# Cross-attention stream: reordered prologue and epilogue (first key tile and first units, last two units) across the tensor, scalar and vector queues

A Trainium2 kernel in raw Bass, reviewed for correctness before it was run.

## The reference

~~~python
import numpy as np
import jax
import jax.numpy as jnp
def _softmax(x, axis=-1):
    return jax.nn.softmax(x, axis=axis)
def _gelu(x):
    return jax.nn.gelu(x, approximate=True)
def _silu(x):
    return jax.nn.silu(x)
def _sigmoid(x):
    return jax.nn.sigmoid(x)
def _layernorm(x, axis=-1, eps=1e-05):
    m = jnp.mean(x, axis=axis, keepdims=True)
    v = jnp.var(x, axis=axis, keepdims=True)
    return (x - m) / jnp.sqrt(v + eps)
def _scatter_add(tgt, idx, src, axis=0):
    return tgt.at[idx].add(src)
def _segment_sum(src, seg, n):
    return jax.ops.segment_sum(src, seg, n)
kernel_name = 'mk_perceiver_d1_seqx_r2_522e7c'
def setup_inputs(seed: int=0):
    np.random.seed(seed)
    _w = jnp.asarray
    def _rec_inputs():
        import jax
        import jax.numpy as jnp
        _rk = jax.random.key(seed)
        x = -0.0002928 + 1 * jax.random.normal(jax.random.fold_in(_rk, 1), (1, 256, 512), jnp.float32)
        _lenS = 256 - jax.random.randint(jax.random.fold_in(_rk, 7), (1,), 0, max(1, 256 // 4) + 1, jnp.int32)
        _lenS2 = 25088 - jax.random.randint(jax.random.fold_in(_rk, 8), (1,), 0, max(1, 25088 // 4) + 1, jnp.int32)
        _ctx_1024P = jax.random.normal(jax.random.fold_in(_rk, 11), (1, 16, 512), jnp.float32)
        _ctx_1024c = jax.random.dirichlet(jax.random.fold_in(_rk, 511), 0.3 * jnp.ones((16,), jnp.float32), (1, 25088))
        _ctx_1024t = jnp.einsum('bsk,bkd->bsd', _ctx_1024c, _ctx_1024P)
        _ctx_1024t = _ctx_1024t * jax.lax.rsqrt(jnp.mean(jnp.square(_ctx_1024t)) + 1e-12) * 0.953939
        ctx_1024 = -1.39393e-06 + 0.999914 * (_ctx_1024t + 0.3 * jax.random.normal(jax.random.fold_in(_rk, 611), (1, 25088, 512), jnp.float32))
        return (x, ctx_1024)
    x, ctx_1024 = _rec_inputs()
    def _L0_xattn_setup():
        import jax, jax.numpy as jnp
        import numpy as np
        NUM_HEADS = 16
        EPS = 1e-05
        def _layernorm(x, gamma, beta):
            mu = jnp.mean(x, axis=-1, keepdims=True)
            var = jnp.var(x, axis=-1, keepdims=True)
            return (x - mu) * jax.lax.rsqrt(var + EPS) * gamma + beta
        key = jax.random.key(seed)
        ks = jax.random.split(key, 10)
        B, L, C = (1, 2048, 512)
        D = C // NUM_HEADS
        s = 0.02
        return {'q': jax.random.normal(ks[0], (B, L, C), dtype=jnp.float32), 'k': jax.random.normal(ks[1], (B, L, C), dtype=jnp.float32), 'v': jax.random.normal(ks[2], (B, L, C), dtype=jnp.float32), 'Wq': jax.random.normal(ks[3], (C, C), dtype=jnp.float32) * s, 'Wk': jax.random.normal(ks[4], (C, C), dtype=jnp.float32) * s, 'Wv': jax.random.normal(ks[5], (C, C), dtype=jnp.float32) * s, 'gq': jnp.ones((D,), jnp.float32), 'bq': jnp.zeros((D,), jnp.float32), 'gk': jnp.ones((D,), jnp.float32), 'bk': jnp.zeros((D,), jnp.float32), 'Wp': jax.random.normal(ks[6], (C, C), dtype=jnp.float32) * s, 'bp': jnp.zeros((C,), jnp.float32)}
    _L0_xattn_all = _L0_xattn_setup()
    _L0_xattn_in = {k: v for k, v in _L0_xattn_all.items() if k in ('Wq', 'Wk', 'Wv', 'gq', 'bq', 'gk', 'bk', 'Wp', 'bp')}
    del _L0_xattn_all
    def _L0_attn_setup():
        import jax, jax.numpy as jnp
        import numpy as np
        B, L, E, H = (1, 2048, 512, 16)
        D = E // H
        EPS = 1e-06
        key = jax.random.key(seed)
        k1, k2, k3 = jax.random.split(key, 3)
        x = jax.random.normal(k1, (B, L, E), dtype=jnp.float32)
        qkv_w = jax.random.normal(k2, (E, 3 * E), dtype=jnp.float32) / np.sqrt(E)
        qkv_b = jnp.zeros((3 * E,), dtype=jnp.float32)
        out_w = jax.random.normal(k3, (E, E), dtype=jnp.float32) / np.sqrt(E)
        out_b = jnp.zeros((E,), dtype=jnp.float32)
        return {'x': x, 'qkv_w': qkv_w, 'qkv_b': qkv_b, 'out_w': out_w, 'out_b': out_b}
    _L0_attn_all = _L0_attn_setup()
    _L0_attn_in = {k: v for k, v in _L0_attn_all.items() if k in ('qkv_w', 'qkv_b', 'out_w', 'out_b')}
    del _L0_attn_all
    def _L0_ffn_setup():
        import jax, jax.numpy as jnp
        import numpy as np
        B, S, H, F, E, K = (2, 1024, 512, 2048, 8, 2)
        def _ln(x, g, b, eps=1e-05):
            m = jnp.mean(x, axis=-1, keepdims=True)
            v = jnp.var(x, axis=-1, keepdims=True)
            return (x - m) / jnp.sqrt(v + eps) * g + b
        def _gelu(x):
            return jax.nn.gelu(x, approximate=False)
        key = jax.random.key(seed)
        ks = jax.random.split(key, 12)
        F2 = F // 2
        return {'hidden_states': jax.random.normal(ks[0], (B, S, H), jnp.float32), 'ln_g': jnp.ones((H,), jnp.float32), 'ln_b': jnp.zeros((H,), jnp.float32), 'router_w': jax.random.normal(ks[1], (H, E), jnp.float32) * 0.01, 'up_W': jax.random.normal(ks[2], (E, H, F), jnp.float32) * 0.02, 'up_b': jnp.zeros((E, F), jnp.float32), 'down_W': jax.random.normal(ks[3], (E, F, H), jnp.float32) * 0.02, 'down_b': jnp.zeros((E, H), jnp.float32), 'spec0_W': jax.random.normal(ks[4], (2, F, F), jnp.float32) * 0.02, 'spec0_b': jnp.zeros((2, F), jnp.float32), 'ln0_g': jnp.ones((2, F), jnp.float32), 'ln0_b': jnp.zeros((2, F), jnp.float32), 'spec1a_W': jax.random.normal(ks[5], (2, F, F2), jnp.float32) * 0.02, 'spec1a_b': jnp.zeros((2, F2), jnp.float32), 'spec1b_W': jax.random.normal(ks[6], (2, F2, F), jnp.float32) * 0.02, 'spec1b_b': jnp.zeros((2, F), jnp.float32), 'ln1_g': jnp.ones((2, F), jnp.float32), 'ln1_b': jnp.zeros((2, F), jnp.float32), 'spec2_W': jax.random.normal(ks[7], (2, F, F), jnp.float32) * 0.02, 'spec2_b': jnp.zeros((2, F), jnp.float32)}
    _L0_ffn_all = _L0_ffn_setup()
    _L0_ffn_in = {k: v for k, v in _L0_ffn_all.items() if k in ('ln_g', 'ln_b', 'router_w', 'up_W', 'up_b', 'down_W', 'down_b', 'spec0_W', 'spec0_b', 'ln0_g', 'ln0_b', 'spec1a_W', 'spec1a_b', 'spec1b_W', 'spec1b_b', 'ln1_g', 'ln1_b', 'spec2_W', 'spec2_b')}
    del _L0_ffn_all
    return {'x': x, 'ctx_1024': ctx_1024, 'L0_xattn_Wq': _L0_xattn_in['Wq'], 'L0_xattn_Wk': _L0_xattn_in['Wk'], 'L0_xattn_Wv': _L0_xattn_in['Wv'], 'L0_xattn_gq': _L0_xattn_in['gq'], 'L0_xattn_bq': _L0_xattn_in['bq'], 'L0_xattn_gk': _L0_xattn_in['gk'], 'L0_xattn_bk': _L0_xattn_in['bk'], 'L0_xattn_Wp': _L0_xattn_in['Wp'], 'L0_xattn_bp': _L0_xattn_in['bp'], 'L0_attn_qkv_w': _L0_attn_in['qkv_w'], 'L0_attn_qkv_b': _L0_attn_in['qkv_b'], 'L0_attn_out_w': _L0_attn_in['out_w'], 'L0_attn_out_b': _L0_attn_in['out_b'], 'L0_ffn_ln_g': _L0_ffn_in['ln_g'], 'L0_ffn_ln_b': _L0_ffn_in['ln_b'], 'L0_ffn_router_w': _L0_ffn_in['router_w'], 'L0_ffn_up_W': _L0_ffn_in['up_W'], 'L0_ffn_up_b': _L0_ffn_in['up_b'], 'L0_ffn_down_W': _L0_ffn_in['down_W'], 'L0_ffn_down_b': _L0_ffn_in['down_b'], 'L0_ffn_spec0_W': _L0_ffn_in['spec0_W'], 'L0_ffn_spec0_b': _L0_ffn_in['spec0_b'], 'L0_ffn_ln0_g': _L0_ffn_in['ln0_g'], 'L0_ffn_ln0_b': _L0_ffn_in['ln0_b'], 'L0_ffn_spec1a_W': _L0_ffn_in['spec1a_W'], 'L0_ffn_spec1a_b': _L0_ffn_in['spec1a_b'], 'L0_ffn_spec1b_W': _L0_ffn_in['spec1b_W'], 'L0_ffn_spec1b_b': _L0_ffn_in['spec1b_b'], 'L0_ffn_ln1_g': _L0_ffn_in['ln1_g'], 'L0_ffn_ln1_b': _L0_ffn_in['ln1_b'], 'L0_ffn_spec2_W': _L0_ffn_in['spec2_W'], 'L0_ffn_spec2_b': _L0_ffn_in['spec2_b']}
def reference(x, ctx_1024, L0_xattn_Wq, L0_xattn_Wk, L0_xattn_Wv, L0_xattn_gq, L0_xattn_bq, L0_xattn_gk, L0_xattn_bk, L0_xattn_Wp, L0_xattn_bp, L0_attn_qkv_w, L0_attn_qkv_b, L0_attn_out_w, L0_attn_out_b, L0_ffn_ln_g, L0_ffn_ln_b, L0_ffn_router_w, L0_ffn_up_W, L0_ffn_up_b, L0_ffn_down_W, L0_ffn_down_b, L0_ffn_spec0_W, L0_ffn_spec0_b, L0_ffn_ln0_g, L0_ffn_ln0_b, L0_ffn_spec1a_W, L0_ffn_spec1a_b, L0_ffn_spec1b_W, L0_ffn_spec1b_b, L0_ffn_ln1_g, L0_ffn_ln1_b, L0_ffn_spec2_W, L0_ffn_spec2_b):
    import jax
    import jax.numpy as jnp
    def _L0_xattn_ref(q, k, v, Wq, Wk, Wv, gq, bq, gk, bk, Wp, bp):
        import jax, jax.numpy as jnp
        import numpy as np
        NUM_HEADS = 16
        EPS = 1e-05
        def _layernorm(x, gamma, beta):
            mu = jnp.mean(x, axis=-1, keepdims=True)
            var = jnp.var(x, axis=-1, keepdims=True)
            return (x - mu) * jax.lax.rsqrt(var + EPS) * gamma + beta
        B, Lq, C = q.shape
        Lk = k.shape[1]
        H = NUM_HEADS
        D = C // H
        scale = D ** (-0.5)
        qh = (q @ Wq.T).reshape(B, Lq, H, D).transpose(0, 2, 1, 3)
        kh = (k @ Wk.T).reshape(B, Lk, H, D).transpose(0, 2, 1, 3)
        vh = (v @ Wv.T).reshape(B, Lk, H, D).transpose(0, 2, 1, 3)
        qh = _layernorm(qh, gq, bq) * scale
        kh = _layernorm(kh, gk, bk)
        attn = jax.nn.sigmoid(jnp.einsum('bhqd,bhkd->bhqk', qh, kh))
        x = jnp.einsum('bhqk,bhkd->bhqd', attn, vh)
        x = x.transpose(0, 2, 1, 3).reshape(B, Lq, C)
        return x @ Wp.T + bp
    def _L0_attn_ref(x, qkv_w, qkv_b, out_w, out_b):
        import jax, jax.numpy as jnp
        import numpy as np
        B, L, E, H = (1, 2048, 512, 16)
        D = E // H
        EPS = 1e-06
        b, l, e = x.shape
        qkv = x @ qkv_w + qkv_b
        q, k, v = jnp.split(qkv, 3, axis=-1)
        q = q.reshape(b, l, H, D).transpose(0, 2, 1, 3)
        k = k.reshape(b, l, H, D).transpose(0, 2, 1, 3)
        v = v.reshape(b, l, H, D).transpose(0, 2, 1, 3)
        q_prime = jax.nn.elu(q) + 1.0
        k_prime = jax.nn.elu(k) + 1.0
        kv_prod = jnp.einsum('bhld,bhle->bhlde', k_prime, v)
        kv_cumsum = jnp.cumsum(kv_prod, axis=2)
        context = jnp.einsum('bhld,bhlde->bhle', q_prime, kv_cumsum)
        k_cumsum = jnp.cumsum(k_prime, axis=2)
        norm = jnp.einsum('bhld,bhld->bhl', q_prime, k_cumsum)
        output = context / (norm[..., None] + EPS)
        output = output.transpose(0, 2, 1, 3).reshape(b, l, e)
        return output @ out_w + out_b
    def _L0_ffn_ref(hidden_states, ln_g, ln_b, router_w, up_W, up_b, down_W, down_b, spec0_W, spec0_b, ln0_g, ln0_b, spec1a_W, spec1a_b, spec1b_W, spec1b_b, ln1_g, ln1_b, spec2_W, spec2_b):
        import jax, jax.numpy as jnp
        import numpy as np
        B, S, H, F, E, K = (2, 1024, 512, 2048, 8, 2)
        def _ln(x, g, b, eps=1e-05):
            m = jnp.mean(x, axis=-1, keepdims=True)
            v = jnp.var(x, axis=-1, keepdims=True)
            return (x - m) / jnp.sqrt(v + eps) * g + b
        def _gelu(x):
            return jax.nn.gelu(x, approximate=False)
        b, s, h = hidden_states.shape
        x = hidden_states.reshape(-1, h)
        nx = _ln(x, ln_g, ln_b)
        logits = nx @ router_w
        probs = jax.nn.softmax(logits, axis=-1)
        _, idx = jax.lax.top_k(probs, K)
        mask = jnp.sum(jax.nn.one_hot(idx, probs.shape[-1], dtype=probs.dtype), axis=1)
        w = probs * mask
        w = w / jnp.sum(w, axis=-1, keepdims=True)
        h1 = _gelu(jnp.einsum('th,ehf->etf', nx, up_W) + up_b[:, None, :])
        i0 = jnp.array([0, 4])
        i1 = jnp.array([1, 5])
        i2 = jnp.array([2, 6])
        s0 = _gelu(_ln(jnp.einsum('etf,efg->etg', h1[i0], spec0_W) + spec0_b[:, None, :], ln0_g[:, None, :], ln0_b[:, None, :]))
        t1 = _gelu(jnp.einsum('etf,efg->etg', h1[i1], spec1a_W) + spec1a_b[:, None, :])
        s1 = _ln(jnp.einsum('etg,egf->etf', t1, spec1b_W) + spec1b_b[:, None, :], ln1_g[:, None, :], ln1_b[:, None, :])
        s2 = _gelu(jnp.einsum('etf,efg->etg', h1[i2], spec2_W) + spec2_b[:, None, :])
        h2 = h1.at[i0].set(s0).at[i1].set(s1).at[i2].set(s2)
        out_e = jnp.einsum('etf,efh->eth', h2, down_W) + down_b[:, None, :]
        y = jnp.einsum('eth,te->th', out_e, w) + x
        return y.reshape(hidden_states.shape)
    x = x + _L0_xattn_ref(_layernorm(x, axis=-1), ctx_1024, ctx_1024, L0_xattn_Wq, L0_xattn_Wk, L0_xattn_Wv, L0_xattn_gq, L0_xattn_bq, L0_xattn_gk, L0_xattn_bk, L0_xattn_Wp, L0_xattn_bp)
    x = x + _L0_attn_ref(_layernorm(x, axis=-1), L0_attn_qkv_w, L0_attn_qkv_b, L0_attn_out_w, L0_attn_out_b)
    x = x + _L0_ffn_ref(_layernorm(x, axis=-1), L0_ffn_ln_g, L0_ffn_ln_b, L0_ffn_router_w, L0_ffn_up_W, L0_ffn_up_b, L0_ffn_down_W, L0_ffn_down_b, L0_ffn_spec0_W, L0_ffn_spec0_b, L0_ffn_ln0_g, L0_ffn_ln0_b, L0_ffn_spec1a_W, L0_ffn_spec1a_b, L0_ffn_spec1b_W, L0_ffn_spec1b_b, L0_ffn_ln1_g, L0_ffn_ln1_b, L0_ffn_spec2_W, L0_ffn_spec2_b)
    return x
_drawn_inputs = setup_inputs
def setup_inputs(seed=0):
    import zlib
    import numpy as np
    out = dict(_drawn_inputs(seed))
    spreads = {'L0_xattn_gq': (1.0, 0.2),
     'L0_xattn_bq': (0.0, 0.39),
     'L0_xattn_gk': (1.0, 0.2),
     'L0_xattn_bk': (0.0, 0.1),
     'L0_xattn_bp': (0.0, 0.8),
     'L0_attn_qkv_b': (0.0, 0.8),
     'L0_attn_out_b': (0.0, 0.8),
     'L0_ffn_ln_g': (1.0, 0.6),
     'L0_ffn_ln_b': (0.0, 0.8),
     'L0_ffn_up_b': (0.0, 0.8),
     'L0_ffn_down_b': (0.0, 0.8),
     'L0_ffn_spec0_b': (0.0, 0.1),
     'L0_ffn_ln0_g': (1.0, 0.2),
     'L0_ffn_ln0_b': (0.0, 0.1),
     'L0_ffn_spec1a_b': (0.0, 0.8),
     'L0_ffn_spec1b_b': (0.0, 0.8),
     'L0_ffn_ln1_g': (1.0, 0.6),
     'L0_ffn_ln1_b': (0.0, 0.8),
     'L0_ffn_spec2_b': (0.0, 0.8)}
    factors = {'L0_attn_qkv_w': 8.0,
     'L0_attn_out_w': 8.0,
     'L0_ffn_router_w': 8.0,
     'L0_ffn_up_W': 8.0,
     'L0_ffn_down_W': 8.0,
     'L0_ffn_spec1a_W': 8.0,
     'L0_ffn_spec1b_W': 8.0,
     'L0_ffn_spec2_W': 8.0}
    for name, (base, spread) in spreads.items():
        noise = np.random.default_rng([zlib.crc32(name.encode()), seed]).standard_normal(out[name].shape)
        drawn = base * np.exp(spread * noise) if base else spread * noise
        out[name] = jnp.asarray(drawn.astype(out[name].dtype))
    for name, factor in factors.items():
        out[name] = (out[name] * factor).astype(out[name].dtype)
    return out
~~~

## The kernel before

This version passed the check below.

Parts that the change does not touch are left out, as marked.

~~~python
from contextlib import ExitStack
import concourse.bass as bass
from concourse import mybir
TOK, C, H, D = 256, 512, 16, 32
NK = 25088
P = 128
TT, CT = TOK // P, C // P
KT = NK // P
HG = P // D
DR = D - 1
CR = H * DR
NG = H // HG
F, E, HALVES = 2048, 8, 2
FT = F // P
UNIT = 3
Q, K, V = 0, 1, 2
CHUNK = 2048
WR = 4
RAW = 2
LAYERS = [
    ("up0", "gelu", 4, "xn", "h1", 0),
    ("up1", "gelu", 4, "xn", "h2", 1),
# ... lines 23 to 33 left out
OUT_TILES = {"up0": 16, "up1": 16, "up2": 16, "up3": 16, "spec0": 16, "spec1a": 8, "spec1b": 16,
             "spec2": 16, "down0": 0, "down1": 0, "down2": 0, "down3": 0}
DOWNS = [name for name, kind, *_ in LAYERS if kind == "down"]
NORMS = ["spec0", "spec1b"]
NORM_OUT = {"spec0": "h2", "spec1b": "h1"}
APPLY_IN = {"spec1b": "spec0", "down2": "spec1b"}
LAST_READER = {"up0": ("down1", 1), "up1": ("down3", 1), "spec1a": ("spec0", 0), "norm spec0": ("spec1a", 0),
               "up2": ("spec1b", 0), "spec2": ("down0", 0), "norm spec1b": ("spec2", 0), "up3": ("down2", 0)}
STEPS = {
# ... lines 43 to 47 left out
SPREAD = 1.0 / (D - D ** 0.5)
def layer_chunks(name, kt):
    return (E // HALVES) if name.startswith("down") else OUT_TILES[name] * kt * P // CHUNK
ROOT_STEPS = 4
ROOT_OPS = 3 + 3 * ROOT_STEPS
CHUNKS = {n: layer_chunks(n, kt) for n, _, kt, *_ in LAYERS}
CHUNKS_HALF = sum(CHUNKS.values())
TILES_HALF = sum(OUT_TILES.values())
EARLY = {n: max(0, OUT_TILES[n] - CHUNKS[n]) for n in CHUNKS}
EARLY_HALF = sum(EARLY.values())
CHUNK_BASE, FILL_BASE, EARLY_BASE, STAGE_BASE = {}, {}, {}, {}
# ... lines 59 to 66 left out
SOURCE = {"spec0": "up0", "spec1a": "up1", "spec1b": "spec1a", "spec2": "up2",
          "down0": "spec0", "down1": "spec1b", "down2": "spec2", "down3": "up3"}
COLS, BIAS_COLS = {}, 0
# ... lines 70 to 73 left out
BIAS = {"up0": ("up_b", 0), "up1": ("up_b", 1), "up2": ("up_b", 2), "up3": ("up_b", 3),
        "spec0": ("spec0_b", 0), "spec1a": ("spec1a_b", 0), "spec1b": ("spec1b_b", 0),
        "spec2": ("spec2_b", 0)}
def perceiver_block(nc, a, out, NKT=KT):
    f32, f32r = mybir.dt.float32, mybir.dt.float32r
    ALU, ACT, AX = mybir.AluOpType, mybir.ActivationFunctionType, mybir.AxisListType.X
    last_unit = (NKT - 1) // UNIT
    life = ExitStack()
    with life:
        def sb(name, shape, dt=f32, scope=life):
            return scope.enter_context(nc.sbuf_tensor(name, shape, dt))
        def ps(name, shape, scope):
            return scope.enter_context(nc.psum_tensor(name, shape, f32))
        def sem(name):
            return life.enter_context(nc.semaphore(name))
# ... lines 89 to 217 left out
        k_dram = [nc.dram_tensor(f"k_dram{i}", (P, HG, C // HG), f32).ap() for i in range(2)]
# ... lines 219 to 248 left out
        def times(it, per, more):
            return per * it + more if isinstance(it, int) else it * per + more
        def tile_of(it, r, more=0):
            return times(it, 2 * UNIT, r + more)
        def unit_of(it, u, more=0):
# ... lines 254 to 287 left out
        def _(sp):
            for name, dst in (("x", x), ("wq", wq), ("wk", wk), ("wv", wv), ("head_cols", head_cols)):
                sp.dma_start(dst[:], a[name]).then_inc(once(name + "_in"), 16)
            def load_ctx(it, r):
                wait(sp, ctx_lo_made, tile_of(it, r, -2))
                t = tile_of(it, r)
                tile = a["ctx"][t] if isinstance(t, int) else \
# ... lines 295 to 302 left out
            def put_keys(it, r):
                sp.wait_ge(k_blocked, tile_of(it, r, 1))
                for b in range(HG):
                    sp.dma_start(k_dram[r % 2][:, b].rearrange("(q d) n -> d q n", q=HG),
                                 k_blocks[r % 2][b * D:(b + 1) * D]).then_inc(k_put[r % 2], 16)
            def get_keys(it, r):
                sp.wait_ge(k_put[r % 2], moved(it, r, HG))
                sp.dma_start(k_rows[r % 2][:], k_dram[r % 2])\
                    .then_inc(k_moved[r % 2], 16)
            def step(it, r, more=True):
                put_keys(it, r)
                if more:
# ... lines 315 to 320 left out
            for r in range(18):
                step(0, r)
                if r == 2:
                    sp.wait_ge(once("q_parts_made"), 1)
                if r >= 2:
                    weight_part(r - 2)
            with sp.Fori(3, NKT // 6) as it:
                for r in range(6):
                    step(it, r)
            for r in range(NKT // 6 * 6, NKT):
                step(0, r, more=(r + 3 < NKT))
            sp.wait_ge(attended_high, last_unit + 1)
            sp.dma_start(w_raw[1][:], a["w"][1]).then_inc(w_in[1], 16)
            with sp.Fori(1, HALVES * CHUNKS_HALF // RAW) as it:
                for i in range(RAW):
                    sp.wait_ge(w_lo_made, it * RAW + (i - RAW + 1))
# ... lines 337 to 343 left out
        def _(pool):
# ... lines 345 to 379 left out
            def low_part(it, r):
                pool.wait_ge(ctx_hi_made, tile_of(it, r, 1))
                wait(pool, v_made, tile_of(it, r, -1))
                g.tensor_tensor(ctx_lo[r % 2][:], raw[r % 3][:], ctx_hi[r % 2][:].bitcast(f32),
                                ALU.subtract).then_inc(ctx_lo_made, 1)
            def deviation(it, r):
                pool.wait_ge(k_sum_made, tile_of(it, r, 1))
                g.tensor_tensor(k_var[:, 1], k_var[:, 0], k_eps[:].to_broadcast([P, H]), ALU.add)\
                    .then_inc(k_var_made, 1)
                pool.wait_ge(k_var_made, tile_of(it, r, 1))
                wait(pool, k_normed, tile_of(it, r))
                g.tensor_tensor(k_var[:, 2], k_var[:, 1], neg_half[:].to_broadcast([P, H]), ALU.pow)\
                    .then_inc(k_dev_made, 1)
            def step(it, r, last=False):
                if not last:
                    low_part(it, r + 1)
                deviation(it, r)
# ... lines 397 to 403 left out
            for r in range(1, 6):
                step(0, r)
            with pool.Fori(1, NKT // 6) as it:
                for r in range(6):
                    step(it, r)
            for r in range(NKT // 6 * 6, NKT):
                step(0, r, last=(r == NKT - 1))
            pool.wait_ge(once("xn_made"), TT)
            pool.wait_ge(once("bias_rows_in"), 16)
            g.tensor_tensor(x[:], x[:], repeat(rows[:, 0], TT), ALU.add).then_inc(once("x_offset"), 1)
            pool.wait_ge(summed_low, last_unit + 1)
            pool.wait_ge(summed_high, last_unit + 1)
            link(g.memset(causal[:], 1.0))
            link(g.affine_select(out=causal[:], in_=causal[:], compare_op=ALU.is_ge, fill=0.0, base=0,
                                 pattern=[[1, P]], channel_multiplier=-1))
            g.memset(ones[:], 1.0).then_inc(once("mid_consts"), 1)
            def half_deviations(tag, first, n):
                for i in range(TT):
                    pool.wait_ge(once(tag + "_var"), i + 1)
                    cols = slice(first + n * i, first + n * (i + 1))
                    g.tensor_tensor(stat[:, 2, cols], stat[:, 3, cols], neg_half[:].to_broadcast([P, n]),
                                    ALU.pow).then_inc(once(tag + "_dev"), 1)
            half_deviations("x1", 0, 1)
            pool.wait_ge(once("x1n_made"), TT)
            g.tensor_tensor(x[:], x[:], repeat(rows[:, 1], TT), ALU.add).then_inc(once("x1_offset"), 1)
            pool.wait_ge(once("x2_made"), 1)
            link(g.memset(mean_w[:], 1.0 / F))
            link(g.memset(lower[:], 1.0))
            g.affine_select(out=lower[:], in_=lower[:], compare_op=ALU.is_ge, fill=0.0, base=-1,
                            pattern=[[1, E], [-1, E]], channel_multiplier=0)\
                .then_inc(once("router_consts"), 1)
            half_deviations("x2", 4, 2)
        @block.scalar
        def _(act):
            s = nc.scalar
            def sigmoid(it, u, run):
                act.wait_ge(s_made, runs_of(it, u, run + 1))
                if run == 0:
                    wait(act, attended_first, unit_of(it, u))
                else:
                    wait(act, attended_high, unit_of(it, u))
                s.activation(probs[run][:], s_ps[:], ACT.Sigmoid).then_inc(probs_made, 1)
            def square(it, r):
                act.wait_ge(k_made, tile_of(it, r, 1))
                wait(act, k_sum_made, tile_of(it, r))
                s.activation(k_sq[:].rearrange("p h d -> p (h d)"), kv_ps[:, 0, 0:CR], ACT.Square,
                             scale=float(D) ** -0.5).then_inc(k_sq_made, 1)
                wait(act, k_normed, tile_of(it, r))
                s.activation(k_c[:].rearrange("p h d -> p (h d)"), kv_ps[:, 0, 0:CR], ACT.Copy)\
                    .then_inc(k_kept, 1)
            def unit(it, u):
                sigmoid(it, u, 0)
                sigmoid(it, u, 1)
                square(it, UNIT * u + 1)
                sigmoid(it, u, 2)
                square(it, UNIT * u + 2)
                sigmoid(it, u, 3)
                square(it, UNIT * u + 3)
            def wk_part(c):
                return s_ps[:, c].rearrange("p j t -> p (j t)")[:, 0:CR]
            for c in range(CT):
                act.wait_ge(once("wk_centred"), c + 1)
                s.activation(wk_hi[:, c], wk_part(c), ACT.Copy).then_inc(once("wk_high"), 1)
                if c == 1:
                    act.wait_ge(once("wv_in"), 16)
                    s.activation(wv_hi[:], wv[:], ACT.Copy).then_inc(once("wv_high"), 1)
            square(0, 0)
            for i in range(TT):
                act.wait_ge(once("q_turned"), i + 1)
                s.activation(q_t[:, :, i * P:(i + 1) * P], q_turned_in[i], ACT.Copy)\
                    .then_inc(once("q_t_made"), 1)
            square(0, 1)
            square(0, 2)
            act.wait_ge(s_made, 1)
            s.activation(probs[0][:], s_ps[:], ACT.Sigmoid).then_inc(probs_made, 1)
            square(0, UNIT)
            act.wait_ge(s_made, 2)
            s.activation(probs[1][:, 0:4], s_ps[:, 0:4], ACT.Sigmoid).then_inc(probs_made, 1)
            with act.Fori(0, (last_unit - 1) // 2) as it:
                unit(it, 1)
                unit(it, 2)
            for run in range(4):
                sigmoid(0, last_unit, run)
            act.wait_ge(attended_high, last_unit + 1)
            def high(half, q, base, i):
                act.wait_ge(w_in[i % RAW], at(half, 8 * CHUNKS_HALF, q, 32, 8 * base + 16 * (i // 2 + 1)))
                act.wait_ge(w_used, at(half, CHUNKS_HALF, q, 4, base + i + 1))
                s.activation(w_hi[i][:], w_raw[i % RAW][:], ACT.Copy).then_inc(w_hi_made, 1)
            high(0, 0, 0, 0)
            high(0, 0, 0, 1)
            for i in range(TT):
                act.wait_ge(once("x1n_turned"), i + 1)
                s.activation(mid_t[:, 2:4, i * P:(i + 1) * P],
                             mid_ps[:, x1_bank[i][1], 0:2 * P].rearrange("p (c t) -> p c t", c=2),
                             ACT.Copy).then_inc(once("x1_t_high"), 1)
            def exponential(i, which):
                act.wait_ge(once("qk_min_made"), 2 * i + (1 if which == K else 2))
                part = qk_min[:, i, which * C:(which + 1) * C]
                s.activation(part, part, ACT.Exp).then_inc(once("qk_exp"), 1)
# ... lines 503 to 523 left out
            for j in range(2):
                act.wait_ge(once("later_values"), j + 1)
                s.activation(mid_t[:, 2 * j:2 * j + 2, P:TOK],
                             mid_ps[:, later_values_bank[j], 0:TOK].rearrange("p (c t) -> p c t", c=2),
# ... lines 528 to 536 left out
            def column(key, half, q, per_q, more):
                first, per = COLS[key]
                i = at(half, per, q, per_q, first + more)
                return vec[:, i:i + 1] if isinstance(i, int) else vec[:, bass.ds(i, 1)]
            def wait_free(half, writer):
# ... lines 542 to 563 left out
            for half in range(HALVES):
                for name, kind, kt, src, dst, e in LAYERS:
# ... lines 566 to 571 left out
                    for q in quads(act, name, kt):
                        for i in range(4):
                            for n in spread_tiles(name, q, i):
                                apply(half, APPLY_IN[name], n)
                            for j in range(per):
# ... lines 577 to 585 left out
                                if kind == "gelu":
                                    act.wait_ge(h_made, at(half, TILES_HALF, q, 4 * per,
                                                           STAGE_BASE[name] + n + 1))
                                    ins = s.activation(stage[slot][:], f_ps[:, slot, 0:TOK], ACT.Gelu, bias=bias)
                                    if not vector_high(name, n):
                                        ins = s.activation(one(hid[dst][0], q * (4 * per) + n),
                                                           f_ps[:, slot, 0:TOK], ACT.Gelu, bias=bias)
                                    ins.then_inc(f_read, 1)
                                else:
                                    if name in APPLY_IN:
                                        act.wait_ge(applied, half * (2 * FT) + (q * (4 * per) + n + 1))
                                    s.activation(one(pre, q * (4 * per) + n), f_ps[:, slot, 0:TOK],
                                                 ACT.Identity, bias=bias).then_inc(f_read, 1)
                            if not (half == HALVES - 1 and name == LAYERS[-1][0]):
                                high(half, q, CHUNK_BASE[name] + 4, i)
                            step, norm = hook(name, q, i)
                            if step == "squares":
                                squares(half, norm)
        @block.vector
        def _(dve):
# ... lines 606 to 644 left out
            def high_part(it, r):
                if isinstance(it, int) and 2 * UNIT * it + r >= NKT:
                    return
                dve.wait_ge(raw_in[r % 3], times(it, 32, 16 * (r // 3 + 1)))
                wait(dve, v_made, tile_of(it, r, -1))
                v.tensor_copy(ctx_hi[r % 2][:], raw[r % 3][:]).then_inc(ctx_hi_made, 1)
            def split_keys(it, r):
                dve.wait_ge(k_moved[r % 2], moved(it, r))
                if not isinstance(it, int) or r >= UNIT:
                    u, place = (r - 1) // UNIT, (r - 1) % UNIT
                    dve.wait_ge(s_made, runs_of(it, u, place + 2))
                hi, lo = (k[r % 3][:].rearrange("p g (b k) -> p b g k", b=HG) for k in (kt_hi, kt_lo))
                rows_ = k_rows[r % 2][:].rearrange("p b (g k) -> p b g k", g=NG)
                v.tensor_copy(hi, rows_).then_inc(kt_hi_made, 1)
                dve.wait_ge(kt_hi_made, tile_of(it, r, 1))
                v.tensor_tensor(lo, rows_, hi.bitcast(f32), ALU.subtract).then_inc(kt_lo_made, 1)
            def copy_values(it, r):
                dve.wait_ge(v_made, tile_of(it, r, 1))
                if not isinstance(it, int) or r >= 2 * UNIT:
                    dve.wait_ge(attended_high, unit_of(it, (r - 1) // UNIT, 0))
                v.tensor_copy(v_sb[r % 6][:], kv_ps[:, 1]).then_inc(v_copied, 1)
            def sum_squares(it, r):
                dve.wait_ge(k_sq_made, tile_of(it, r, 1))
                v.tensor_reduce(k_var[:, 0], k_sq[:], AX, ALU.add).then_inc(k_sum_made, 1)
            def normalise(it, r):
                dve.wait_ge(k_kept, tile_of(it, r, 1))
                dve.wait_ge(k_dev_made, tile_of(it, r, 1))
                wait(dve, k_blocked, tile_of(it, r))
                v.tensor_tensor(k_n[:, :, 0:DR], k_c[:], per_row(k_var[:, 2], DR), ALU.mult)\
                    .then_inc(k_normed, 1)
                dve.wait_ge(k_normed, tile_of(it, r, 1))
                wait(dve, kt_lo_made, tile_of(it, r, -1))
                v.transpose(k_blocks[r % 2][:].rearrange("p q (g k) -> p q g k", g=NG),
                            k_n[:].rearrange("p (g q) d -> p q g d", g=NG)).then_inc(k_blocked, 1)
            def sum_outputs(it, u, first=False):
                for half, attended, summed in ((0, attended_low, summed_low), (1, attended_high, summed_high)):
                    part = slice(2 * half, 2 * half + 2)
                    dve.wait_ge(attended, unit_of(it, u, 1))
                    if first:
                        v.tensor_copy(o_sum[:, part], o_ps[:, part]).then_inc(summed, 1)
                    else:
                        dve.wait_ge(summed, unit_of(it, u))
                        v.tensor_tensor(o_sum[:, part], o_sum[:, part], o_ps[:, part], ALU.add).then_inc(summed, 1)
            def step(it, r, split=True):
                high_part(it, r + 1)
                sum_squares(it, r)
                copy_values(it, r)
                normalise(it, r)
                if split:
                    split_keys(it, r - 1)
            def unit(it, u, first=False):
                sum_outputs(it, u - 1, first)
                split_keys(it, UNIT * u)
                step(it, UNIT * u + 1, split=False)
                step(it, UNIT * u + 2)
                step(it, UNIT * u + 3)
            dve.wait_ge(once("consts"), 1)
            dve.wait_ge(once("x_in"), 16)
            layernorm_rows(xn, x, "x")
            dve.wait_ge(once("xn_turned"), TT)
            v.tensor_copy(x_t[:], x_turned_in).then_inc(once("x_t_made"), 1)
            dve.wait_ge(once("own_head_made"), 1)
            dve.wait_ge(once("head_cols_in"), 16)
            gq, bq, gk, bk = (head_cols[:, i:i + 1] for i in range(4))
            link(v.tensor_scalar(key_map[:, :, 0:DR], basis[:].rearrange("p (b d) -> p b d", b=HG), gk, None, ALU.mult))
            link(v.tensor_scalar(key_map[:, :, DR], own_head[:], bk, None, ALU.mult))
            link(v.tensor_scalar(query_map[:], key_map[:], gq, float(D) ** -0.5, ALU.mult, ALU.mult))
            v.tensor_scalar(shift_in[:], bq, float(D) ** -0.5, None, ALU.mult).then_inc(once("maps_made"), 1)
            def wk_low(c):
                dve.wait_ge(once("wk_high"), c + 1)
                v.tensor_tensor(wk_lo[:, c], s_ps[:, c].rearrange("p j t -> p (j t)")[:, 0:CR],
                                wk_hi[:, c].bitcast(f32), ALU.subtract).then_inc(once("wk_split"), 1)
            wk_low(0)
# ... lines 718 to 728 left out
            query_moments(1)
            query_rows(0)
            sum_squares(0, 0)
            query_rows(1)
            copy_values(0, 0)
            high_part(0, 2)
            normalise(0, 0)
            sum_squares(0, 1)
            copy_values(0, 1)
            dve.wait_ge(once("shift_copied"), 1)
            dve.wait_ge(once("q_based"), 1)
            link(v.tensor_scalar(q_hi[:], q_based, shift[:], None, ALU.add))
            v.scalar_tensor_tensor(q_lo[:], q_based, shift[:], q_hi[:].bitcast(f32), ALU.add, ALU.subtract)\
                .then_inc(once("q_parts_made"), 1)
            normalise(0, 1)
            split_keys(0, 0)
            for r in range(2, UNIT + 1):
                step(0, r)
            unit(0, 1, first=True)
            unit(0, 2)
            with dve.Fori(0, (last_unit - 5) // 2) as it:
                unit(it, 3)
                unit(it, 4)
            unit(0, last_unit - 2)
            unit(0, last_unit - 1)
            sum_outputs(0, last_unit - 1)
            split_keys(0, NKT - 1)
            sum_outputs(0, last_unit)
            dve.wait_ge(once("x_offset"), 1)
            def normalised_rows(i):
                dve.wait_ge(once("x1_dev"), i + 1)
                v.tensor_scalar(xn[:, i], x[:, i], row_mean[:, i, 0:1], stat[:, 2, i:i + 1],
                                ALU.subtract, ALU.mult).then_inc(once("x1n_made"), 1)
            for i in range(TT):
                dve.wait_ge(once("cross_made"), i + 1)
                link(v.tensor_tensor(x[:, i], x[:, i], mid_ps[:, cross_bank[i]], ALU.add))
                if i == 1:
                    normalised_rows(0)
                link(v.bn_stats(row_stat[:, i], x[:, i]))
                link(v.bn_aggr(row_mean[:, i], row_stat[:, i]))
                v.tensor_scalar(stat[:, 3, i:i + 1], row_mean[:, i, 1:2], 1e-5, None, ALU.add)\
                    .then_inc(once("x1_var"), 1)
            normalised_rows(1)
            for i in range(TT):
                dve.wait_ge(once("x1n_turned"), i + 1)
                v.tensor_copy(mid_t[:, 0:2, i * P:(i + 1) * P],
# ... lines 775 to 886 left out
            def low_applied(half, norm, n):
# ... lines 888 to 891 left out
                v.tensor_tensor(lo, stage[n % 4][:], hi.bitcast(f32), ALU.subtract).then_inc(h_made, 1)
            def normalisation(half, step, norm):
                k0 = NORMS.index(norm) if norm else 0
                var, root, scratch = moment[:, 1], moment[:, 2], moment[:, 3]
# ... lines 896 to 958 left out
            for half in range(HALVES):
                for name, kind, kt, src, dst, e in LAYERS:
# ... lines 961 to 966 left out
                    for q in quads(dve, name, kt):
                        for i in range(4):
# ... lines 969 to 975 left out
                            if kind == "down" and i == 3:
                                for t in range(TT):
                                    add_expert(half, name, e, t)
                            if not (half == HALVES - 1 and name == LAYERS[-1][0]):
                                low(half, q, CHUNK_BASE[name] + 4, i)
                            normalisation(half, *hook(name, q, i))
# ... lines 982 to 986 left out
        def _(pe):
# ... lines 988 to 997 left out
            for c in range(CT):
                for b in range(CT):
                    dst = s_ps[:, c].rearrange("p j t -> p (j t)")[:, b * HG * DR:(b + 1) * HG * DR]
                    ins = t.matmul(dst, wk[:, b, c * P:(c + 1) * P], basis[:], start=True, stop=True)
                ins.then_inc(once("wk_centred"), 1)
            pe.wait_ge(once("maps_made"), 1)
            t.matmul(kv_ps[:, 0, 0:1], key_map[:].rearrange("p h d -> p (h d)"), shift_in[:], start=True, stop=True)\
                .then_inc(once("shift_made"), 1)
            pe.wait_ge(once("x_t_made"), 1)
# ... lines 1007 to 1013 left out
            def project(it, r, which, c, n):
# ... lines 1015 to 1019 left out
                if c == CT - 1 and n == 2:
                    ins.then_inc((k_made, v_made)[which], 1)
            def projection(it, r, first=0, last=24, summed=None):
                for m in range(first, last):
                    if m == 0:
                        pe.wait_ge(ctx_lo_made, tile_of(it, r, 1))
                        wait(pe, k_kept, tile_of(it, r))
                        if summed is not None:
                            pe.wait_ge(summed_low, unit_of(it, summed, 1))
                    if m == 12:
                        wait(pe, v_copied, tile_of(it, r))
                        if summed is not None:
                            pe.wait_ge(summed_high, unit_of(it, summed, 1))
                    project(it, r, m // 12, m % 12 // 3, m % 3)
            def slot(k, h):
                if h < 2:
                    return (h, k) if k < 2 else (4 + h, 1)
                return (2 + h, 0) if k == 0 else (h, k - 1)
            def scores(it, u, run):
                wait(pe, probs_made, runs_of(it, u, run))
                for k in range(UNIT):
                    number = UNIT * run + k
                    r, grp = UNIT * u - 2 + number // NG, number % NG
                    if k == 0 or grp == 0:
                        pe.wait_ge(kt_lo_made, tile_of(it, r, 1))
                    ins = score_group(r, grp, k, runs_of(it, u, run + 1))
                ins.then_inc(s_made, 1)
            def score_group(r, grp, k, runs):
                if k == 2:
                    pe.wait_ge(s_begun, runs * 2)
                hi, lo = kt_hi[r % 3], kt_lo[r % 3]
                for n, (key, q) in enumerate(((hi, q_hi), (hi, q_lo), (lo, q_hi))):
                    for h in range(HG):
                        own = slice(D * h, D * h + D)
                        bank, side = slot(k, h)
                        ins = t.matmul(s_ps[:, bank, side], key[own, grp], q[own, grp],
                                       start=(n == 0), stop=(n == 2))
                        if k == 0 and n == 2 and h >= 2:
                            ins.then_inc(s_begun, 1)
                return ins
            def attend(r, grp, number, start=False):
                for h in range(HG):
                    first = P * grp + D * h
                    bank, side = slot(number % UNIT, h)
                    ins = t.matmul(o_ps[D * h:D * h + D, grp], v_sb[r % 6][:, first:first + D],
                                   probs[number // UNIT][:, bank, side], start=start, stop=False,
                                   skip_group_check=True)
                return ins
            def attend_unit(it, u):
                first = UNIT * u - 2
                pe.wait_ge(probs_made, runs_of(it, u, 4))
                pe.wait_ge(v_copied, tile_of(it, first, 2 * UNIT))
                pe.wait_ge(k_kept, tile_of(it, first, 2 * UNIT))
                for grp in range(3):
                    ins = attend(first, grp, grp, start=(grp != 1))
                ins.then_inc(attended_first, 1)
                for j in (1, 2):
                    for grp in (0, 1):
                        ins = attend(first + j, grp, NG * j + grp)
                ins.then_inc(attended_low, 1)
                attend(first, 3, 3)
                for j in (1, 2):
                    for grp in (2, 3):
                        ins = attend(first + j, grp, NG * j + grp)
                ins.then_inc(attended_high, 1)
            def unit(it, u):
                scores(it, u, 0)
                attend_unit(it, u - 1)
                scores(it, u, 1)
                projection(it, UNIT * u + 1, summed=u - 1)
                scores(it, u, 2)
                projection(it, UNIT * u + 2)
                scores(it, u, 3)
                projection(it, UNIT * u + 3)
            pe.wait_ge(once("wk_split"), CT)
            pe.wait_ge(once("shift_copied"), 1)
            projection(0, 0, 0, 12)
            pe.wait_ge(once("wv_split"), 2)
            projection(0, 0, 12, 24)
            projection(0, 1, 0, 12)
            for i in range(TT):
                pe.wait_ge(once("q_rows_made"), i + 1)
                for grp in range(NG):
                    ins = t.transpose(q_turned_in[i][:, grp],
                                      big[0][:, i, grp * P:(grp + 1) * P], ident[:])
                ins.then_inc(once("q_turned"), 1)
            projection(0, 1, 12, 24)
            pe.wait_ge(once("q_t_made"), TT)
            for grp in range(NG):
                ins = t.matmul(q_based[:, grp], query_map[:].rearrange("p h d -> p (h d)"), q_t[:, grp],
                               start=True, stop=True)
            ins.then_inc(once("q_based"), 1)
            projection(0, 2)
            pe.wait_ge(once("q_parts_made"), 1)
            pe.sem_inc(w_used, 2)
            pe.wait_ge(kt_lo_made, 1)
            for grp in range(3):
                ins = score_group(0, grp, grp, 1)
            ins.then_inc(s_made, 1)
            projection(0, 3)
            pe.wait_ge(probs_made, 1)
            pe.sem_inc(s_begun, 2)
            score_group(0, 3, 1, 2).then_inc(s_made, 1)
            scores(0, 1, 0)
            pe.wait_ge(probs_made, 2)
            pe.wait_ge(v_copied, UNIT + 1)
            pe.wait_ge(k_kept, UNIT + 1)
            attend(0, 0, 0, start=True)
            attend(0, 1, 1).then_inc(attended_low, 1)
            attend(0, 2, 2, start=True).then_inc(attended_first, 1)
            attend(0, 3, 4).then_inc(attended_high, 1)
            scores(0, 1, 1)
            projection(0, 4, summed=0)
            scores(0, 1, 2)
            projection(0, 5)
            scores(0, 1, 3)
            projection(0, 6)
            unit(0, 2)
            with pe.Fori(0, (last_unit - 3) // 2) as it:
                unit(it, 3)
                unit(it, 4)
            first = UNIT * last_unit - 2
            scores(0, last_unit, 0)
            attend_unit(0, last_unit - 1)
            scores(0, last_unit, 1)
            pe.wait_ge(summed_low, last_unit)
            pe.wait_ge(summed_high, last_unit)
            for run in range(4):
                pe.wait_ge(probs_made, runs_of(0, last_unit, run + 1))
                for k in range(UNIT):
                    number = UNIT * run + k
                    grp = number % NG
                    ins = attend(first + number // NG, grp, number, start=(number in (0, 2)))
                    if number == NG * 2 + 1:
                        ins.then_inc(attended_low, 1)
                if run < 2:
                    scores(0, last_unit, run + 2)
            ins.then_inc(attended_high, 1)
            def cross(c, i):
                return t.matmul(mid_ps[:, cross_bank[i]], o_sum[:, c, i * P:(i + 1) * P], wp[:, c],
                                start=(c == 0), stop=(c == CT - 1))
            pe.wait_ge(once("wp_in"), 16 * CT)
            pe.wait_ge(summed_low, last_unit + 1)
            for c in range(2):
                for i in range(TT):
                    cross(c, i)
            pe.wait_ge(summed_high, last_unit + 1)
            for i in range(TT):
                cross(2, i)
                cross(3, i).then_inc(once("cross_made"), 1)
            turn_rows(lambda c, i: mid_ps[:, x1_bank[i][c // 2], c % 2 * P:(c % 2 + 1) * P], xn, "x1n_made",
                      "x1n_turned")
            def piece(i, which):
                pe.wait_ge(once("x1_t_low"), TT if which == V else i + 1)
                pe.wait_ge(once("x1_t_high"), i + 1)
# ... lines 1175 to 1191 left out
            def lin_scores(banks, keys, queries, made):
                for grp in range(NG):
                    for h in range(HG):
                        own = slice(D * h, D * h + D)
                        ins = t.matmul(mid_ps[:, banks[h], grp * P:(grp + 1) * P],
                                       qk_t[own, K, grp, keys * P:(keys + 1) * P],
                                       qk_t[own, Q, grp, queries * P:(queries + 1) * P], start=True, stop=True)
                ins.then_inc(once(made), 1)
            def lin_values(dst, grp, keys, scores, start, stop):
                for h in range(HG):
                    first = 2 * C + P * grp + D * h
                    ins = t.matmul(dst[D * h:D * h + D], qkv[:, keys, first:first + D], scores[:, h, grp],
                                   start=start, stop=stop, skip_group_check=True)
                return ins
            pe.wait_ge(once("qkv_w_in"), 16 * 3 * CT)
# ... lines 1207 to 1222 left out
            for grp in range(NG):
                ins = lin_values(mid_ps[:, first_values_bank, grp * P:(grp + 1) * P], grp, 0, first_scores,
                                 True, True)
            ins.then_inc(once("first_values"), 1)
            pe.wait_ge(once("qk_t_made"), 4)
# ... lines 1228 to 1239 left out
            for j in range(2):
                for grp in (2 * j, 2 * j + 1):
                    dst = mid_ps[:, later_values_bank[j], (grp - 2 * j) * P:(grp - 2 * j + 1) * P]
                    lin_values(dst, grp, 0, first_scores, True, False)
                    ins = lin_values(dst, grp, 1, later_scores, False, True)
                ins.then_inc(once("later_values"), 1)
            for c in range(CT):
                pe.wait_ge(once("later_values_t"), c // 2 + 1)
# ... lines 1248 to 1251 left out
            def router(name, q, i):
# ... lines 1253 to 1266 left out
                if (name, q, i) == ("spec1b", 0, 3):
                    pe.wait_ge(once("gate_t_made"), 1)
                    pe.wait_ge(once("down_b_in"), 16)
                    for t_ in range(TT):
                        t.matmul(y_ps[:, t_], gate_t[:, t_ * P:(t_ + 1) * P], down_b[:], start=True, stop=True)\
                            .then_inc(y_made, 1)
            def moments(half, step, norm):
                k0 = NORMS.index(norm) if norm else 0
                if step == "mean":
# ... lines 1276 to 1331 left out
def kernel(**inputs):
# ... lines 1333 to 1358 left out
    arrays = {
# ... lines 1360 to 1365 left out
        "head_cols": np.tile(np.stack([xa["gq"], xa["bq"], xa["gk"], xa["bk"]], axis=1), (HG, 1)),
# ... lines 1367 to 1381 left out
    given = {k: nc.dram_tensor(k + "_dram", v.shape, mybir.dt.from_np(v.dtype), kind="ExternalInput").ap()
             for k, v in arrays.items()}
    out = nc.dram_tensor("out_dram", (P, TT, C), mybir.dt.float32, kind="ExternalOutput").ap()
# ... lines 1385 to 1388 left out
~~~

## The change

The change fills tensor-engine gaps at the two ends of the key/value stream. At the start, tile 0's probabilities go into `probs[2]` and `probs[3]`, so unit 1's first two runs can be scored before tile 0 is attended, and the projections of tiles 3 and 4 are split into key and value halves around the scores. At the end, the value half of the last tile is projected after unit `last_unit - 1` has been attended, and the last unit's scores are issued earlier. The scalar and vector queues are peeled and reordered to match, with the loop bounds adjusted.

~~~diff
--- before.py
+++ after.py
@@ -435,11 +435,13 @@
             half_deviations("x2", 4, 2)
         @block.scalar
         def _(act):
             s = nc.scalar
-            def sigmoid(it, u, run):
+            def sigmoid(it, u, run, reused=True):
                 act.wait_ge(s_made, runs_of(it, u, run + 1))
-                if run == 0:
+                if not reused:
+                    pass
+                elif run == 0:
                     wait(act, attended_first, unit_of(it, u))
                 else:
                     wait(act, attended_high, unit_of(it, u))
                 s.activation(probs[run][:], s_ps[:], ACT.Sigmoid).then_inc(probs_made, 1)
@@ -474,15 +476,23 @@
                     .then_inc(once("q_t_made"), 1)
             square(0, 1)
             square(0, 2)
             act.wait_ge(s_made, 1)
-            s.activation(probs[0][:], s_ps[:], ACT.Sigmoid).then_inc(probs_made, 1)
+            s.activation(probs[2][:], s_ps[:], ACT.Sigmoid).then_inc(probs_made, 1)
             square(0, UNIT)
             act.wait_ge(s_made, 2)
-            s.activation(probs[1][:, 0:4], s_ps[:, 0:4], ACT.Sigmoid).then_inc(probs_made, 1)
-            with act.Fori(0, (last_unit - 1) // 2) as it:
-                unit(it, 1)
-                unit(it, 2)
+            s.activation(probs[3][:, 0:4], s_ps[:, 0:4], ACT.Sigmoid).then_inc(probs_made, 1)
+            sigmoid(0, 1, 0, reused=False)
+            square(0, UNIT + 1)
+            sigmoid(0, 1, 1, reused=False)
+            sigmoid(0, 1, 2)
+            square(0, UNIT + 2)
+            sigmoid(0, 1, 3)
+            square(0, UNIT + 3)
+            unit(0, 2)
+            with act.Fori(0, (last_unit - 3) // 2) as it:
+                unit(it, 3)
+                unit(it, 4)
             for run in range(4):
                 sigmoid(0, last_unit, run)
             act.wait_ge(attended_high, last_unit + 1)
             def high(half, q, base, i):
@@ -684,17 +694,18 @@
                         v.tensor_copy(o_sum[:, part], o_ps[:, part]).then_inc(summed, 1)
                     else:
                         dve.wait_ge(summed, unit_of(it, u))
                         v.tensor_tensor(o_sum[:, part], o_sum[:, part], o_ps[:, part], ALU.add).then_inc(summed, 1)
-            def step(it, r, split=True):
+            def step(it, r, split=True, values=True):
                 high_part(it, r + 1)
                 sum_squares(it, r)
-                copy_values(it, r)
+                if values:
+                    copy_values(it, r)
                 normalise(it, r)
                 if split:
                     split_keys(it, r - 1)
-            def unit(it, u, first=False):
-                sum_outputs(it, u - 1, first)
+            def unit(it, u):
+                sum_outputs(it, u - 1)
                 split_keys(it, UNIT * u)
                 step(it, UNIT * u + 1, split=False)
                 step(it, UNIT * u + 2)
                 step(it, UNIT * u + 3)
@@ -743,17 +754,26 @@
             normalise(0, 1)
             split_keys(0, 0)
             for r in range(2, UNIT + 1):
                 step(0, r)
-            unit(0, 1, first=True)
+            step(0, UNIT + 1, values=False)
+            sum_outputs(0, 0, first=True)
+            copy_values(0, UNIT + 1)
+            step(0, UNIT + 2)
+            step(0, UNIT + 3)
             unit(0, 2)
             with dve.Fori(0, (last_unit - 5) // 2) as it:
                 unit(it, 3)
                 unit(it, 4)
             unit(0, last_unit - 2)
-            unit(0, last_unit - 1)
+            sum_outputs(0, last_unit - 2)
+            split_keys(0, NKT - 4)
+            step(0, NKT - 3, split=False)
+            step(0, NKT - 2)
+            step(0, NKT - 1, values=False)
             sum_outputs(0, last_unit - 1)
             split_keys(0, NKT - 1)
+            copy_values(0, NKT - 1)
             sum_outputs(0, last_unit)
             dve.wait_ge(once("x_offset"), 1)
             def normalised_rows(i):
                 dve.wait_ge(once("x1_dev"), i + 1)
@@ -1064,12 +1084,12 @@
                     ins = t.matmul(o_ps[D * h:D * h + D, grp], v_sb[r % 6][:, first:first + D],
                                    probs[number // UNIT][:, bank, side], start=start, stop=False,
                                    skip_group_check=True)
                 return ins
-            def attend_unit(it, u):
+            def attend_unit(it, u, later_values=0):
                 first = UNIT * u - 2
                 pe.wait_ge(probs_made, runs_of(it, u, 4))
-                pe.wait_ge(v_copied, tile_of(it, first, 2 * UNIT))
+                pe.wait_ge(v_copied, tile_of(it, first, 2 * UNIT - later_values))
                 pe.wait_ge(k_kept, tile_of(it, first, 2 * UNIT))
                 for grp in range(3):
                     ins = attend(first, grp, grp, start=(grp != 1))
                 ins.then_inc(attended_first, 1)
@@ -1115,46 +1135,58 @@
             pe.wait_ge(kt_lo_made, 1)
             for grp in range(3):
                 ins = score_group(0, grp, grp, 1)
             ins.then_inc(s_made, 1)
-            projection(0, 3)
+            projection(0, 3, 0, 12)
             pe.wait_ge(probs_made, 1)
             pe.sem_inc(s_begun, 2)
             score_group(0, 3, 1, 2).then_inc(s_made, 1)
+            projection(0, 3, 12, 24)
             scores(0, 1, 0)
-            pe.wait_ge(probs_made, 2)
+            projection(0, 4, 0, 12)
+            scores(0, 1, 1)
             pe.wait_ge(v_copied, UNIT + 1)
-            pe.wait_ge(k_kept, UNIT + 1)
-            attend(0, 0, 0, start=True)
-            attend(0, 1, 1).then_inc(attended_low, 1)
-            attend(0, 2, 2, start=True).then_inc(attended_first, 1)
-            attend(0, 3, 4).then_inc(attended_high, 1)
-            scores(0, 1, 1)
-            projection(0, 4, summed=0)
+            pe.wait_ge(k_kept, UNIT + 2)
+            attend(0, 0, 6, start=True)
+            attend(0, 1, 7).then_inc(attended_low, 1)
+            attend(0, 2, 8, start=True).then_inc(attended_first, 1)
+            attend(0, 3, 10).then_inc(attended_high, 1)
             scores(0, 1, 2)
-            projection(0, 5)
+            projection(0, 4, 12, 24, summed=0)
+            projection(0, 5, summed=0)
             scores(0, 1, 3)
             projection(0, 6)
             unit(0, 2)
-            with pe.Fori(0, (last_unit - 3) // 2) as it:
+            with pe.Fori(0, (last_unit - 5) // 2) as it:
                 unit(it, 3)
                 unit(it, 4)
+            unit(0, last_unit - 2)
+            scores(0, last_unit - 1, 0)
+            attend_unit(0, last_unit - 2)
+            scores(0, last_unit - 1, 1)
+            projection(0, NKT - 3, summed=last_unit - 2)
+            scores(0, last_unit - 1, 2)
+            projection(0, NKT - 2)
+            scores(0, last_unit - 1, 3)
+            projection(0, NKT - 1, 0, 12)
             first = UNIT * last_unit - 2
             scores(0, last_unit, 0)
-            attend_unit(0, last_unit - 1)
+            attend_unit(0, last_unit - 1, later_values=1)
             scores(0, last_unit, 1)
+            projection(0, NKT - 1, 12, 24, summed=last_unit - 1)
+            scores(0, last_unit, 2)
             pe.wait_ge(summed_low, last_unit)
-            pe.wait_ge(summed_high, last_unit)
+            pe.wait_ge(v_copied, NKT)
             for run in range(4):
                 pe.wait_ge(probs_made, runs_of(0, last_unit, run + 1))
                 for k in range(UNIT):
                     number = UNIT * run + k
                     grp = number % NG
                     ins = attend(first + number // NG, grp, number, start=(number in (0, 2)))
                     if number == NG * 2 + 1:
                         ins.then_inc(attended_low, 1)
-                if run < 2:
-                    scores(0, last_unit, run + 2)
+                if run == 0:
+                    scores(0, last_unit, 3)
             ins.then_inc(attended_high, 1)
             def cross(c, i):
                 return t.matmul(mid_ps[:, cross_bank[i]], o_sum[:, c, i * P:(i + 1) * P], wp[:, c],
                                 start=(c == 0), stop=(c == CT - 1))
~~~

## The check

The check is the build for the chip, then a run in the instruction-level simulator with its race detector on. The run must end, and the outputs must be finite and agree with the reference within bounds. The ways it can end:

A. it passes
B. a data race: two accesses to the same memory (SBUF, PSUM or DRAM) that nothing orders, a PSUM bank conflict among them
C. a semaphore race: a wait that different increments can meet, or an increment or clear that is not ordered with a wait and can change what the wait sees
D. deadlock or hang: instructions wait on each other for ever, whether the build finds the cycle, the simulator stops, or the run times out
E. NaN or inf turns up in an output or on the way
F. wrong values: finite, but they differ from the reference by more than the check allows
G. a read of memory that was never written or still holds another tile's data, or an access out of bounds
H. the build refuses the kernel: no space, an operand or instruction that the hardware rules do not allow, or a check of the builder such as low-precision accumulation
I. the chip stops the program with an error

## The review, before the run

With `NK` = 25088 there are 196 tiles and `last_unit` = 65. Unit 0 is tile 0, and unit u holds tiles 3u-2 to 3u. Unit 0 makes two score runs and every other unit four, so `runs_of(0, u, n)` is 4u-2+n.

**Loop coverage.**
- Scalar: units 1 and 2 are peeled, then 31 trips cover 3 to 64, then 65.
- Tensor: 30 trips cover 3 to 62, then 63, 64 and 65 are explicit.
- Vector: 30 trips cover 3 to 62, then `unit(0, 63)`, then unit 64 written out.
- `v_copied` still totals 196, `attended_low`, `attended_high` and `summed_*` 66, and `probs_made` 262.

**PSUM shared by `kv_ps` and `o_ps` (least trust).** The waits imply that keys share a bank with output groups 0 and 1, and values with groups 2 and 3.
- Start: tile 4's keys are now projected before tile 0 is attended. `pe.wait_ge(k_kept, UNIT + 2)` is 5, which covers tile 4's key read. `v_copied` at 4 covers tile 3's values, the last ones written.
- `projection(0, 4, 12, 24, summed=0)` then waits for `summed_high` at 1. `projection(0, 5, summed=0)` waits for `summed_low` at 1 before touching the key bank.
- End: `attend_unit(0, 64, later_values=1)` asks `v_copied` for 195 and `k_kept` for 196. That fits, since tile 195 has keys projected but no values.
- `projection(0, 195, 12, 24, summed=64)` waits for `summed_high` at 65, which replaces the removed explicit wait.
- The last attends wait for `summed_low` at 65 and `v_copied` at 196, so both banks are drained.

**`probs` reuse.** Tile 0's attends use numbers 6, 7, 8 and 10, hence `probs[2]` and `probs[3]`. Number 10 has k = 1, the slot `score_group(0, 3, 1, 2)` wrote, in banks 0 to 3. `reused=False` skips the wait only on the first writes of `probs[0]` and `probs[1]`. `sigmoid(0, 1, 2)` and `(0, 1, 3)` wait for `attended_high` at 1. The dropped `probs_made` wait of 2 is implied by `scores(0, 1, 1)`, which waits for 3.

**Deadlock at the start.**
- `scores(0, 1, 0)` needs `probs_made` 2 and `kt_lo_made` 2; both precede it.
- Scalar `square(0, 4)` needs tile 4's keys, which come after that score.
- Vector `step(0, 4, values=False)` needs `v_made` 4 and `k_sq_made` 5, with no dependence on an attend. It ends in `split_keys(3)`, which `scores(0, 1, 2)` needs.
- Only then does the vector engine wait for tile 0's attends. `copy_values(0, 4)` follows, as tile 4's values come after the sums.

**Deadlock at the end.**
- `scores(0, 65, 1)` needs tile 194's split, done in `step(0, 195, values=False)` before `sum_outputs(0, 64)`.
- `scores(0, 65, 2)` needs `split_keys(195)`, which does not wait for tile 195's values.
- Those values are already queued on the tensor engine, so `copy_values(0, 195)` completes. `scores(0, 65, 3)` follows the first attends and needs only the third sigmoid, whose `attended_high` of 65 is already met.

**Other buffers.**
- `ctx_hi` and `ctx_lo` of a tile with split projections survive until its values are done: `high_part(6)` waits for `v_made` 5, as does `low_part(6)`.
- `kt_hi[0]` is overwritten by tile 3 after `s_made` 2, so tile 0 is fully scored.
- `v_sb[3]` takes tile 195 after `attended_high` 64, which covers tile 189.
- `s_begun` still gains 2 per run.
- `k_blocks[0]` is rewritten by tile 4 after `kt_lo_made` 3.

**Start flags and numerics.** Each output bank still opens with a clearing matmul (groups 0 and 2), so the PSUM page's accumulation rule holds. The arithmetic is unchanged. `probs[2]` is first written earlier than before, but only after `q_parts_made` and the first scores, so setup work is ordered before it.

A 93%, B 2%, C 1%, D 2%, E 0%, F 1%, G 0.5%, H 0.5%, I 0%.

Forecast: A

## The result

The version passed the check. It also gave the right result on a Trainium2 chip.

## Which parts matter

Each of these was run through the same check:

- the change without its part at lines 1119 to 1134 (from `projection(0, 3)`) of the kernel before: read memory that it had not written, or went out of bounds ("RuntimeError: Attempt to read data for sbuf tensor probs0 (id: 24) accessed memory that's potentially conflicting with /   - wk_rows (line 84, ")

## Why

**Tile 0's probabilities.** The scalar queue writes them to `probs[2]` and `probs[3][:, 0:4]`. The tensor queue reads them through `probs[number // UNIT]` with numbers 6, 7, 8 and 10. These give buffers 2, 2, 2 and 3, and slot numbers `number % UNIT` of 0, 1, 2 and 1, which match the `k` of `score_group(0, grp, grp, 1)` and `score_group(0, 3, 1, 2)`. The old wait on `probs_made` 2 is covered by `scores(0, 1, 1)`, which waits for 3.

The run with the tensor part left out decides how tight this is. There the attends still used numbers 0, 1, 2 and 4, so they read `probs[0]` and `probs[1]`. Their `probs_made` 2 wait was met by the writes into the other two buffers. `probs[0]` was first written by `sigmoid(0, 1, 0, reused=False)`, and nothing ordered that before the read. The simulator refused a read of `probs0` as "potentially conflicting with" `wk_rows`. The semaphore count was right and the buffer was wrong.

**Early reuse of the key bank.** Tile 4's keys are now projected before tile 0 is attended, and the waits suggest that `kv_ps` and `o_ps` share banks; their declarations are left out. `pe.wait_ge(k_kept, UNIT + 2)` is 5, so the scalar engine has copied tile 4's keys out first. With the old `UNIT + 1` the wait would be met by tile 3. `scores(0, 1, 1)` would not help, because its `probs_made` 3 comes before `square(0, UNIT + 1)` on the scalar queue. If the banks are shared, the attends could overwrite keys still being read (not run).

**Return to projections.** `projection(0, 4, 12, 24, summed=0)` waits for `summed_high` 1, and `projection(0, 5, summed=0)` for `summed_low` 1. Without the second `summed=0` tile 5's keys would wait for the sum of groups 0 and 1 just through the vector queue's order, in which the write that raises `summed_high` follows the one that raises `summed_low` (not run).

**The end, tensor queue.** `attend_unit(0, last_unit - 1, later_values=1)` asks `v_copied` for 190 + 6 - 1 = 195. It stands before `projection(0, NKT - 1, 12, 24, summed=last_unit - 1)` on the same queue. With the default 0 it would wait for 196, held by `copy_values(0, NKT - 1)`, which itself needs that later projection. That would be a deadlock (not run).

**The end, vector queue.** `step(0, NKT - 1, values=False)` stands before `sum_outputs(0, last_unit - 1)`. Had it kept its copy, the vector queue would stop there for `v_made` 196, ahead of `split_keys(194)` in the same step. `scores(0, last_unit, 1)` needs that split and stands before the last value projection on the tensor queue, so neither would move (not run).

**The last attends.** `pe.wait_ge(v_copied, NKT)` guards both the values bank and `v_sb[3]`. `summed_high` 65 is already required by the preceding value projection, which replaces the removed line. `summed_low` 65 is still waited for directly.

**Accumulation.** Groups 0 and 2 carry `start`, and no projection stands between them and groups 1 and 3. By the PSUM page the starting matmul clears the written-bits of its bank and quadrants, so the first matmul of each group without it overwrites.

**Not settled.** Only one part was left out on its own, and it removed the whole tensor prologue at once. It shows that the tensor queue's buffer numbers must follow the scalar queue's, and says nothing of the individual `k_kept`, `summed` or `later_values` terms. By the code that mixture would also have hung had the read been accepted: the vector queue's `step(0, UNIT + 1, values=False)` needs tile 4's keys, and the old `projection(0, 4, summed=0)` waits for a sum that stands after that step (not reached in the run). No timing is shown.

## On a chip

The result states that this version was also right on a Trainium2 chip, so the pass does not rest on the simulator alone. The PSUM page says two engines in one bank and quadrant at once raise an error, and that colliding reads mostly get wrong data. Nothing shown says how many chip runs were made or whether other timings were tried.

## The review in hindsight

The forecast was right. The deciding steps were the counts at both ends: `k_kept` 5 before tile 0's attends, `v_copied` 195 for unit 64, and `copy_values(0, NKT - 1)` placed after the sums. The mapping of numbers 6, 7, 8 and 10 to `probs[2]` and `probs[3]`, which the partial run showed to be essential, was also worked out correctly.

One closing step was weaker than it read: "`probs[2]` is first written earlier than before, but only after `q_parts_made` and the first scores, so setup work is ordered before it." The tool message names `probs0` and `wk_rows` as possibly conflicting memory, so the `probs` buffers may share space with setup tensors. The buffer layout is in lines left out, and the sentence did not say that it assumed one. The pass supports the conclusion. The same question for `probs[3]` was not raised.

## What to carry to other kernels

When a change moves data to another buffer of a set, check the producer's and the consumer's index together: a count semaphore says that some write happened, not which buffer it filled. The partial run met its `probs_made` count and still read a buffer that had not been written. A changed order can also change which buffer is touched first, so compare that with any earlier tensor in the same space. In PSUM, follow each start flag by bank and quadrant.
